# Splitting the part-two setup semaphore, reordering the first loads and clears, and shortening the stacked contraction

A Trainium2 kernel in raw Bass, reviewed for correctness before it was run.

## The reference

~~~python
import numpy as np
import jax
import jax.numpy as jnp
def _softmax(x, axis=-1):
    return jax.nn.softmax(x, axis=axis)
def _gelu(x):
    return jax.nn.gelu(x, approximate=True)
def _silu(x):
    return jax.nn.silu(x)
def _sigmoid(x):
    return jax.nn.sigmoid(x)
def _layernorm(x, axis=-1, eps=1e-05):
    m = jnp.mean(x, axis=axis, keepdims=True)
    v = jnp.var(x, axis=axis, keepdims=True)
    return (x - m) / jnp.sqrt(v + eps)
def _scatter_add(tgt, idx, src, axis=0):
    return tgt.at[idx].add(src)
def _segment_sum(src, seg, n):
    return jax.ops.segment_sum(src, seg, n)
kernel_name = 'mk_sandwich_d1_jaxref_r4_e6cff5'
def setup_inputs(seed: int=0):
    np.random.seed(seed)
    _w = jnp.asarray
    def _L0_attn_setup():
        import math
        import jax, jax.numpy as jnp
        import numpy as np
        A = 256
        H = 16
        HS = A // H
        M = 64
        ITERS = 6
        def split_heads(t):
            B, L, _ = t.shape
            return t.reshape(B, L, H, HS).transpose(0, 2, 1, 3)
        def moore_penrose_pinv(x, num_iter):
            abs_x = jnp.abs(x)
            col = abs_x.sum(axis=-1).max(axis=-1)
            row = abs_x.sum(axis=-2).max(axis=-1)
            z = jnp.swapaxes(x, -1, -2) / (col * row)[..., None, None]
            I = jnp.eye(x.shape[-1], dtype=x.dtype)
            for _ in range(num_iter):
                xz = x @ z
                z = 0.25 * z @ (13.0 * I - xz @ (15.0 * I - xz @ (7.0 * I - xz)))
            return z
        key = jax.random.key(seed)
        ks = jax.random.split(key, 6)
        x = jax.random.normal(ks[0], (4, 1024, A), dtype=jnp.float32)
        s = 1.0 / math.sqrt(A)
        Wk = jax.random.normal(ks[1], (A, A), dtype=jnp.float32) * s
        Wq = jax.random.normal(ks[2], (A, A), dtype=jnp.float32) * s
        Wv = jax.random.normal(ks[3], (A, A), dtype=jnp.float32) * s
        Wo = jax.random.normal(ks[4], (A, A), dtype=jnp.float32) * s
        bo = jnp.zeros((A,), dtype=jnp.float32)
        return {'x': x, 'Wk': Wk, 'Wq': Wq, 'Wv': Wv, 'Wo': Wo, 'bo': bo}
    _L0_attn_in = _L0_attn_setup()
    def _L0_ffn_setup():
        import jax, jax.numpy as jnp
        import numpy as np
        DIM = 256
        def _reference_tuple_inner(x, W_r, W_k, W_v, mu_r, mu_k):
            B, T, C = x.shape
            x_prev = jnp.concatenate([jnp.zeros((B, 1, C), x.dtype), x[:, :-1, :]], axis=1)
            xr = mu_r * x + (1.0 - mu_r) * x_prev
            xk = mu_k * x + (1.0 - mu_k) * x_prev
            r = jax.nn.sigmoid(jnp.einsum('btc,dc->btd', xr, W_r))
            k = jnp.einsum('btc,dc->btd', xk, W_k)
            k_act = jnp.square(jax.nn.relu(k))
            out = r * jnp.einsum('btc,dc->btd', k_act, W_v)
            new_state = x[:, -1, :]
            return (out, new_state)
        key = jax.random.key(seed)
        ks = jax.random.split(key, 6)
        B, T, C = (8, 512, DIM)
        x = jax.random.normal(ks[0], (B, T, C), dtype=jnp.float32)
        s = 1.0 / np.sqrt(C)
        W_r = jax.random.uniform(ks[1], (C, C), jnp.float32, -s, s)
        W_k = jax.random.uniform(ks[2], (C, C), jnp.float32, -s, s)
        W_v = jax.random.uniform(ks[3], (C, C), jnp.float32, -s, s)
        mu_r = jax.random.uniform(ks[4], (C,), jnp.float32)
        mu_k = jax.random.uniform(ks[5], (C,), jnp.float32)
        return {'x': x, 'W_r': W_r, 'W_k': W_k, 'W_v': W_v, 'mu_r': mu_r, 'mu_k': mu_k}
    _L0_ffn_in = _L0_ffn_setup()
    _d = {'L0_attn_x': _L0_attn_in['x'], 'L0_attn_Wk': _L0_attn_in['Wk'], 'L0_attn_Wq': _L0_attn_in['Wq'], 'L0_attn_Wv': _L0_attn_in['Wv'], 'L0_attn_Wo': _L0_attn_in['Wo'], 'L0_attn_bo': _L0_attn_in['bo'], 'L0_ffn_W_r': _L0_ffn_in['W_r'], 'L0_ffn_W_k': _L0_ffn_in['W_k'], 'L0_ffn_W_v': _L0_ffn_in['W_v'], 'L0_ffn_mu_r': _L0_ffn_in['mu_r'], 'L0_ffn_mu_k': _L0_ffn_in['mu_k']}
    _x0 = _d['L0_attn_x']
    _d['L0_attn_x'] = jax.random.normal(jax.random.fold_in(jax.random.key(seed), 1), (8, 2048, 256), dtype=_x0.dtype)
    del _x0
    return _d
def reference(L0_attn_x, L0_attn_Wk, L0_attn_Wq, L0_attn_Wv, L0_attn_Wo, L0_attn_bo, L0_ffn_W_r, L0_ffn_W_k, L0_ffn_W_v, L0_ffn_mu_r, L0_ffn_mu_k):
    def _L0_attn_ref(x, Wk, Wq, Wv, Wo, bo):
        import math
        import jax, jax.numpy as jnp
        import numpy as np
        A = 256
        H = 16
        HS = A // H
        M = 64
        ITERS = 6
        def split_heads(t):
            B, L, _ = t.shape
            return t.reshape(B, L, H, HS).transpose(0, 2, 1, 3)
        def moore_penrose_pinv(x, num_iter):
            abs_x = jnp.abs(x)
            col = abs_x.sum(axis=-1).max(axis=-1)
            row = abs_x.sum(axis=-2).max(axis=-1)
            z = jnp.swapaxes(x, -1, -2) / (col * row)[..., None, None]
            I = jnp.eye(x.shape[-1], dtype=x.dtype)
            for _ in range(num_iter):
                xz = x @ z
                z = 0.25 * z @ (13.0 * I - xz @ (15.0 * I - xz @ (7.0 * I - xz)))
            return z
        B, L, _ = x.shape
        k = split_heads(x @ Wk)
        q = split_heads(x @ Wq)
        v = split_heads(x @ Wv)
        q = q / math.sqrt(HS)
        denom = L // M
        q_l = q.reshape(B, H, M, denom, HS).sum(axis=-2) / denom
        k_l = k.reshape(B, H, M, denom, HS).sum(axis=-2) / denom
        s1 = jax.nn.softmax(jnp.einsum('bhld,bhmd->bhlm', q, k_l), axis=-1)
        s2 = jax.nn.softmax(jnp.einsum('bhmd,bhnd->bhmn', q_l, k_l), axis=-1)
        s3 = jax.nn.softmax(jnp.einsum('bhmd,bhld->bhml', q_l, k), axis=-1)
        z_star = moore_penrose_pinv(s2, ITERS)
        out = s1 @ (z_star @ (s3 @ v))
        out = out.transpose(0, 2, 1, 3).reshape(B, L, A)
        return out @ Wo + bo
    def _L0_ffn_ref(x, W_r, W_k, W_v, mu_r, mu_k):
        import jax, jax.numpy as jnp
        import numpy as np
        DIM = 256
        def _reference_tuple_inner(x, W_r, W_k, W_v, mu_r, mu_k):
            B, T, C = x.shape
            x_prev = jnp.concatenate([jnp.zeros((B, 1, C), x.dtype), x[:, :-1, :]], axis=1)
            xr = mu_r * x + (1.0 - mu_r) * x_prev
            xk = mu_k * x + (1.0 - mu_k) * x_prev
            r = jax.nn.sigmoid(jnp.einsum('btc,dc->btd', xr, W_r))
            k = jnp.einsum('btc,dc->btd', xk, W_k)
            k_act = jnp.square(jax.nn.relu(k))
            out = r * jnp.einsum('btc,dc->btd', k_act, W_v)
            new_state = x[:, -1, :]
            return (out, new_state)
        return _reference_tuple_inner(x, W_r, W_k, W_v, mu_r, mu_k)[0]
    x = L0_attn_x
    x = x + _layernorm(_L0_attn_ref(_layernorm(x, axis=-1), L0_attn_Wk, L0_attn_Wq, L0_attn_Wv, L0_attn_Wo, L0_attn_bo), axis=-1)
    x = x + _layernorm(_L0_ffn_ref(_layernorm(x, axis=-1), L0_ffn_W_r, L0_ffn_W_k, L0_ffn_W_v, L0_ffn_mu_r, L0_ffn_mu_k), axis=-1)
    return x
_drawn_inputs = setup_inputs
def setup_inputs(seed=0):
    import zlib
    import numpy as np
    out = dict(_drawn_inputs(seed))
    spreads = {'L0_attn_bo': (0.0, 0.1)}
    factors = {}
    for name, (base, spread) in spreads.items():
        noise = np.random.default_rng([zlib.crc32(name.encode()), seed]).standard_normal(out[name].shape)
        drawn = base * np.exp(spread * noise) if base else spread * noise
        out[name] = jnp.asarray(drawn.astype(out[name].dtype))
    for name, factor in factors.items():
        out[name] = (out[name] * factor).astype(out[name].dtype)
    return out
~~~

## The kernel before

This version passed the check below.

Parts that the change does not touch are left out, as marked.

~~~python
from contextlib import ExitStack
import concourse.bass as bass
from concourse import mybir
F32 = mybir.dt.float32
F16 = mybir.dt.float16
ALU = mybir.AluOpType
ACT = mybir.ActivationFunctionType
AX = mybir.AxisListType
P = 128
HALF = P // 2
def sandwich(nc, x, Wk, Wq, Wv, Wo, bo, W_r, W_k, W_v, mu_r, mu_k, out):
    B, L, A = x.shape
    H, HS, M, ITERS = 16, 16, 64, 6
    KB = A // P
    HB = H // KB
    PAIRS, PB = H // 2, H // 2 // KB
    CH = 512
    NC, NT = L // CH, CH // P
    DEN = L // M
    TM = P // DEN
    EPS = 1e-5
    QSCALE = HS ** -0.5
    assert HS * HB == P and M == HALF and NC == 4 and NT == 4
    ctx = ExitStack()
    with ctx:
        def sb(name, shape, dt=F32, c=ctx):
            return c.enter_context(nc.sbuf_tensor(name, shape, dt))
        def sem(name):
            return ctx.enter_context(nc.semaphore(name))
        bank = [ctx.enter_context(nc.psum_tensor(f"bank{i}", [P, 512], F32)) for i in range(2)]
        wide = [ctx.enter_context(nc.psum_tensor(f"wide{i}", [P, 1024], F32)) for i in range(2)]
        acc = [ctx.enter_context(nc.psum_tensor(f"acc{i}", [P, 512], F32)) for i in range(2)]
        lm_dram = nc.dram_tensor("landmarks", [B, P, 4 * KB * M], F16).ap()
        zt_dram = nc.dram_tensor("inverse", [B, P, PAIRS * M], F32).ap()
# ... lines 35 to 44 left out
        WS = 16.0
# ... lines 46 to 59 left out
        NCONST = 14
        NW = 7 + 1 + 2
        part1 = ctx.enter_context(ExitStack())
        GR = 4
        ROWS = range(GR)
        NTL = NC * NT
# ... lines 66 to 83 left out
        X = [sb(f"X{s}", [P, PAIRS, M], c=part1) for s in ROWS]
        XT = [sb(f"XT{s}", [P, PAIRS, M], c=part1) for s in ROWS]
# ... lines 86 to 93 left out
        XS, ZS, SS = 64.0, 16.0, 16.0
# ... lines 95 to 119 left out
        STATS = ([("st", 0), ("st", 1)] + [k for s in range(2, GR) for k in (("pw", s - 2), ("st", s))]
# ... lines 121 to 204 left out
                act.wait_ge(self.ln_made, g + 1)
                nc.scalar.activation(self.rstd[c % self.copies][:, :], self.ln[:, :], ACT.Exp,
                                     scale=-0.5).then_inc(self.rstd_made, 1)
            def apply(self, dve, dst, src, g, c):
                dve.wait_ge(self.rstd_made, g + 1)
                k = c % self.copies
                for t in range(NT):
                    ins = nc.vector.tensor_scalar(dst[:, t, :], src[:, t, :], self.mv[k][:, t, 0:1],
                                                  self.rstd[k][:, t:t + 1], ALU.subtract, ALU.mult)
                ins.then_inc(self.applied, 1)
        norm_x = Norm("norm_x", 2)
        norm_y = Norm("norm_y")
        norm_m = Norm("norm_m")
        norm_f = Norm("norm_f")
        setup2 = sem("setup2")
        x_in = [sem(f"x_in{i}") for i in range(2)]
        xhat_read = sem("xhat_read")
        bank_full = [sem(f"bank{i}_full") for i in range(2)]
        bank_drained = [sem(f"bank{i}_drained") for i in range(2)]
        wide_full = [sem(f"wide{i}_full") for i in range(2)]
        wide_drained = [sem(f"wide{i}_drained") for i in range(2)]
        acc_full = [sem(f"acc{i}_full") for i in range(2)]
        acc_drained = [sem(f"acc{i}_drained") for i in range(2)]
        x_hi = sem("x_hi")
        q_hi = sem("q_hi")
        k_hi = sem("k_hi")
        m3_max = sem("m3_max")
        q_bd_in = sem("q_bd_in")
        kA_bd_in = sem("kA_bd_in")
        kE_bd_in = sem("kE_bd_in")
        k_stack_in = sem("k_stack_in")
        q_stack_in = sem("q_stack_in")
        NKS = 3 * 4
# ... lines 238 to 256 left out
        NEXT = ("X", "XA", "R", "A", "B1", "B2", "C1", "C2", "M", "F")
        PRO = [("X", 0), ("X", 1), ("XA", 0), ("R", 0), ("XA", 1), ("A", 0), ("X", 2), ("B1", 0), ("R", 1),
# ... lines 259 to 262 left out
        BODY = [("W", 0), ("D", 0), ("E", 0), ("V", 0), ("X", 0), ("H", 0), ("D", 1), ("O", 0), ("XA", 0),
# ... lines 264 to 273 left out
        LAST = [k for k in BODY if k[0] not in NEXT]
        USES = {"X": (0, 0, 0), "R": (1, 0, 0), "A": (2, 0, 1), "B1": (0, 1, 0), "B2": (0, 1, 0),
# ... lines 276 to 313 left out
        def _(sp):
# ... lines 315 to 322 left out
            with sp.Fori(0, B // GR) as i:
                for s in ROWS:
                    n = i * GR + s
                    sp.wait_ge(p_pooled, i * GR + max(s + 1 - NX1, 0))
                    hold(sp)
                    sp.dma_start(x1in[s % NX1][:, :, :], x[bass.ds(n, 1)].rearrange("a (t p) n -> p (a t) n", p=P))\
                        .then_inc(p_in[s], 16)
                for s in ROWS:
                    n = i * GR + s
                    sp.wait_ge(p_dve, of(dve_steps, i, "lmlo", s))
                    hold(sp)
                    sp.dma_start(lm_dram[bass.ds(n, 1)].rearrange("a p n -> p (a n)"),
                                 lm16[s][:, :, :, :].rearrange("p a k m -> p (a k m)")).then_inc(lm_out, 16)
            sp.wait_ge(lm_out, 16 * B)
            sp.wait_ge(zt_out, 16 * B)
            sp.wait_ge(p_pe, len(pe_steps) * B // GR)
            sp.wait_ge(setup2, 8)
            def load_q(b):
                load_bd(q_bd, False, 0, b, q_bd_in)
                src = lm_dram[bass.ds(b, 1)].rearrange("a p (t w k m) -> p (a t) w k m", t=2, w=2, k=KB)
                for slot, t in enumerate((0, 1, 0)):
                    for h in range(HB):
                        q, j = h // 2, h % 2
                        r = slice(32 * slot + HS * j, 32 * slot + HS * (j + 1))
                        sp.dma_start(q_stack[r, q::PB, j * M:(j + 1) * M],
                                     src[h * HS:(h + 1) * HS, t, 0, :, :]).then_inc(q_stack_in, 16)
            def load_bd(dst, lo, key, b, done):
                n = 2 if lo else 1
                src = lm_dram[bass.ds(b, 1)].rearrange("a p (t w k m) -> p (a t) w k m", t=2, w=2, k=KB)
                for h in range(HB):
                    r = slice(h * HS, (h + 1) * HS)
                    for t in range(n):
                        sp.dma_start(dst[r, t, :, h, :], src[r, t, key, :, :]).then_inc(done, 16)
            def load_x(b, c):
                if not (isinstance(b, int) and c < 2):
                    sp.wait_ge(norm_x.applied, b * NC + c - 1)
                    hold(sp)
                src = x[bass.ds(b, 1), c * CH:(c + 1) * CH, :].rearrange("a (t p) n -> p (a t) n", p=P)
                sp.dma_start(xin[c % 2][:, :, :], src).then_inc(x_in[c % 2], 16)
            def stage_X(at, b, c):
                if c == 0:
                    if not isinstance(b, int):
                        sp.wait_ge(m3_max, b)
                        hold(sp)
                    load_bd(kA_bd, False, 1, b, kA_bd_in)
                    if isinstance(b, int):
                        load_q(b)
                if isinstance(b, int):
                    load_x(b, c)
            def stage_XA(at, b, c):
                if not isinstance(b, int) and c < 2:
                    load_x(b, c + 2)
            def stage_B1(at, b, c):
                for k in range(KB):
                    sp.wait_ge(acc_drained[k], at["A", c].acc + 1)
                hold(sp)
                for slot, src in enumerate((kh, kh, kl)):
                    for q in range(PB):
                        sp.dma_start(k_stack[32 * slot:32 * slot + 32, q::PB, c * CH:(c + 1) * CH],
                                     src[32 * q:32 * q + 32, :, :]).then_inc(k_stack_in, 16)
            def stage_F(at, b, c):
                if c:
                    return
                if not isinstance(b, int):
                    sp.wait_ge(k_bd_free, b)
                    sp.wait_ge(zt_free, b)
                    hold(sp)
                load_bd(kE_bd, True, 1, b, kE_bd_in)
                sp.dma_start(zt[:, :, :].rearrange("p a m -> p (a m)"),
                             zt_dram[bass.ds(b, 1)].rearrange("a p n -> p (a n)")).then_inc(zt_in, 16)
            def stage_W(at, b, c):
                if not isinstance(b, int):
                    load_x(b + 1, 0)
                    load_x(b + 1, 1)
                    sp.wait_ge(q_bd_free, b + 1)
                    hold(sp)
                    load_q(b + 1)
            def stage_E(at, b, c):
                sp.wait_ge(xm_made, b * NC + c)
                hold(sp)
                src = x[bass.ds(b, 1), c * CH:(c + 1) * CH, :].rearrange("a (t p) n -> p (a t) n", p=P)
                sp.dma_start(xres[:, :, :], src).then_inc(res_in[c % 2], 16)
            def stage_GA(at, b, c):
                sp.wait_ge(fin_made, b * NC + c + 1)
                hold(sp)
                dst = out[bass.ds(b, 1), c * CH:(c + 1) * CH, :].rearrange("a (t p) n -> p (a t) n", p=P)
                sp.dma_start(dst, ob[c % 2][:, :, :]).then_inc(fin_out[c % 2], 16)
            part2_program(sp, {"X": stage_X, "B1": stage_B1, "XA": stage_XA, "F": stage_F, "W": stage_W,
                               "E": stage_E, "GA": stage_GA})
            for i in range(2):
                sp.wait_ge(fin_out[i], 16 * B * NC // 2)
        @block.gpsimd
        def _(pool):
# ... lines 416 to 420 left out
            g.memset(neg_sel[:, :, :], 0.0).then_inc(const_made, 1)
            pool.wait_ge(const_made, 5)
            g.affine_select(out=ident[:, :], in_=ident[:, :], compare_op=ALU.not_equal, fill=1.0, base=0,
                            pattern=[[-1, P]], channel_multiplier=1).then_inc(const_made, 1)
            o = M - TM
            g.affine_select(out=pool_w[:, :], in_=pool_w[:, :], compare_op=ALU.is_ge, fill=0.0, base=DEN * o,
                            pattern=[[-DEN, 2 * M - TM]], channel_multiplier=1).then_inc(const_made, 1)
            pool.wait_ge(const_made, 7)
            g.affine_select(out=pool_w[:, :], in_=pool_w[:, :], compare_op=ALU.is_ge, fill=0.0,
                            base=DEN - 1 - DEN * o, pattern=[[DEN, 2 * M - TM]],
                            channel_multiplier=-1).then_inc(const_made, 1)
            g.affine_select(out=head_mask[:, :], in_=head_mask[:, :], compare_op=ALU.is_ge, fill=0.0, base=0,
                            pattern=[[-HS, HB]], channel_multiplier=1).then_inc(const_made, 1)
            pool.wait_ge(const_made, 9)
            g.affine_select(out=head_mask[:, :], in_=head_mask[:, :], compare_op=ALU.is_ge, fill=0.0,
                            base=HS - 1, pattern=[[HS, HB]], channel_multiplier=-1).then_inc(const_made, 1)
            op = ones_pair[:, :].rearrange("p (h d) -> p h d", h=2)
            g.affine_select(out=op, in_=op, compare_op=ALU.is_ge, fill=0.0, base=0,
                            pattern=[[-M, 2], [0, HS]], channel_multiplier=1).then_inc(const_made, 1)
            pool.wait_ge(const_made, 11)
            g.affine_select(out=op, in_=op, compare_op=ALU.is_ge, fill=0.0, base=M - 1,
                            pattern=[[M, 2], [0, HS]], channel_multiplier=-1).then_inc(const_made, 1)
            ns = neg_sel[:, :, :].rearrange("k p (j m) -> k p j m", j=2)
            g.affine_select(out=ns, in_=ns, compare_op=ALU.not_equal, fill=-1.0, base=0,
                            pattern=[[-2, PAIRS], [-1, 2], [0, M]], channel_multiplier=1).then_inc(const_made, 1)
            pool.wait_ge(const_made, 6)
            g.tensor_tensor(eye[:, :], ident[:, 0:M], ident[:, M:P], ALU.add).then_inc(const_made, 1)
            for s in ROWS:
                for t in (XT_bd, ST_bd, ZT_bd):
                    g.memset(t[s][:, :, :, :], 0.0).then_inc(p_zero, 1)
            pool.wait_ge(p_pe, len(pe_steps) * B // GR)
            pool.wait_ge(p_dve, len(dve_steps) * B // GR)
            pool.wait_ge(lm_out, 16 * B)
            pool.wait_ge(zt_out, 16 * B)
            g.memset(q_bd[:, :, :, :, :], 0.0).then_inc(setup2, 1)
            g.memset(kA_bd[:, :, :, :, :], 0.0).then_inc(setup2, 1)
            g.memset(kE_bd[:, :, :, :, :], 0.0).then_inc(setup2, 1)
            g.memset(wbd[:, :, :, :], 0.0).then_inc(setup2, 1)
            g.memset(q_stack[:, :, :], 0.0).then_inc(setup2, 1)
            pool.wait_ge(setup2, 5)
            g.memset(k_stack[3 * 32:P, :, :], 0.0).then_inc(setup2, 1)
            pool.wait_ge(setup2, 6)
            g.memset(k_stack[3 * 32:3 * 32 + 1, :, :], 1.0).then_inc(setup2, 1)
            pool.wait_ge(setup2, 7)
            g.memset(m1T[:, :], 0.0).then_inc(setup2, 1)
            g.memset(vv[:, :, :, HS:HS + 1], 1.0).then_inc(setup2, 1)
            def stage_OA(at, b, c):
                n = b * NC + c
                pool.wait_ge(res_in[c % 2], 16 * (b * 2 + c // 2 + 1))
                pool.wait_ge(norm_y.applied, n + 1)
                pool.wait_ge(fin_made, b * NC + max(c - 2, 0))
                g.tensor_tensor(xm[c % 3][:, :, :], yy[:, :, :], xres[:, :, :],
                                ALU.add).then_inc(xm_made, 1)
            def stage_T(at, b, c):
                u, n = at["T", c].bank, b * NC + c
                pool.wait_ge(xk_made, n)
                pool.wait_ge(carry, n + 1)
                for k in range(KB):
                    pool.wait_ge(bank_drained[k], u + 1)
                g.tensor_tensor(xkT[:, :, :], x2T[:, :, 1:CH + 1], x2T[:, :, 0:CH],
                                ALU.subtract).then_inc(dx_made, 1)
            def stage_GA(at, b, c):
                pool.wait_ge(norm_f.applied, b * NC + c + 1)
                g.tensor_tensor(ob[c % 2][:, :, :], ob[c % 2][:, :, :], xm[c % 3][:, :, :],
                                ALU.add).then_inc(fin_made, 1)
            part2_program(pool, {"OA": stage_OA, "T": stage_T, "GA": stage_GA})
        @block.scalar
        def _(act):
# ... lines 489 to 497 left out
            with act.Fori(0, B // GR) as i:
                for s in ROWS:
                    act.wait_ge(p_dve, of(dve_steps, i, "mv", s))
                    sc.activation(ln1[s][:, :], mv1[s][:, :, 1], ACT.Ln, bias=EPS).then_inc(p_act, 1)
                    act.wait_ge(p_act, of(act_steps, i, "ln", s))
                    sc.activation(rstd1[s][:, :], ln1[s][:, :], ACT.Exp, scale=-0.5).then_inc(p_act, 1)
                for s in ROWS:
                    act.wait_ge(p_pe, of(pe_steps, i, "lT", s))
                    sc.activation(xlT[s][:, :, :], pb[s][1][:, 0:KB * M].rearrange("p (k m) -> p k m", k=KB),
                                  ACT.Copy).then_inc(p_act, 1)
                for s in ROWS:
                    act.wait_ge(p_pe, of(pe_steps, i, "qk", s))
                    qk = pb[s][0][:, 0:2 * KB * M].rearrange("p (a k m) -> p a k m", a=2, k=KB)
                    sc.activation(qlT[s][:, 0, :, :], qk[:, 0, :, :], ACT.Copy, scale=QSCALE).then_inc(p_act, 1)
                    sc.activation(qlT[s][:, 1, :, :], qk[:, 1, :, :], ACT.Copy).then_inc(p_act, 1)
                    act.wait_ge(p_act, of(act_steps, i, "kl", s))
                    act.wait_ge(lm_out, 16 * GR * i)
                    sc.activation(lm16[s][:, 0:2, :, :], qlT[s][:, :, :, :], ACT.Copy).then_inc(p_act, 1)
                for s in ROWS:
                    act.wait_ge(p_dve, of(dve_steps, i, "shift", s))
                    sc.activation(X[s][:, :, :], X[s][:, :, :], ACT.Exp).then_inc(p_act, 1)
                for s in ROWS:
                    act.wait_ge(p_pe, of(pe_steps, i, "XT", s))
                    sc.activation(XT[s][:, :, :], pm(pb[s][0]), ACT.Copy).then_inc(p_act, 1)
                    act.wait_ge(p_act, of(act_steps, i, "XT", s))
                    sc.activation(ST_d[s][:, :, 0, :], XT[s][:, :, :], ACT.Copy, scale=XS).then_inc(p_act, 1)
                for s in ROWS:
                    act.wait_ge(p_dve, of(dve_steps, i, "gXT", s))
                    sc.activation(Z_d[s][:, :, 0, :], XT[s][:, :, :], ACT.Copy, scale=ZS).then_inc(p_act, 1)
                    sc.activation(ZT_d[s][:, :, 0, :], X[s][:, :, :], ACT.Copy, scale=ZS).then_inc(p_act, 1)
                def high(name, it, s, dst, src, scale):
                    act.wait_ge(p_pe, of(pe_steps, i, name, it, s))
                    sc.activation(dst[s][:, :, 0, :], pm(src), ACT.Copy, scale=scale).then_inc(p_act, 1)
                for it in range(ITERS):
                    for s in ROWS:
                        high("S", it, s, ST_d, pb[s][0], SS / (XS * ZS))
                    if it < ITERS - 1:
                        for s in ROWS:
                            if it == 0:
                                act.wait_ge(p_dve, of(dve_steps, i, "ZTlo", s))
                            else:
                                act.wait_ge(p_dve, of(dve_steps, i, "ZTlo", it - 1, s))
                            act.wait_ge(p_zero, 3 * GR)
                            for j in range(2):
                                r = slice(j * HALF, (j + 1) * HALF)
                                ins = sc.activation(ZT_bd[s][r, :, :, j * M:(j + 1) * M], ZT_d[s][r, :, :, :], ACT.Copy)
                            ins.then_inc(p_act, 1)
                    for s in ROWS:
                        high("T2", it, s, ST_d, pb[s][1], -1.0 / SS)
# ... lines 547 to 552 left out
                for s in ROWS:
                    n = i * GR + s
                    act.wait_ge(p_dve, of(dve_steps, i, "ZTlo", ITERS - 1, s))
                    hold(act)
                    act.dma_start(zt_dram[bass.ds(n, 1)].rearrange("a p n -> p (a n)"),
                                  X[s][:, :, :].rearrange("p a m -> p (a m)")).then_inc(zt_out, 16)
            act.wait_ge(p_pe, len(pe_steps) * B // GR)
            act.wait_ge(p_dve, len(dve_steps) * B // GR)
            act.wait_ge(lm_out, 16 * B)
            act.wait_ge(zt_out, 16 * B)
# ... lines 563 to 587 left out
            def stage_F(at, b, c):
                u = at["F", 0].wide
                for t in range(c * NT, (c + 1) * NT):
                    act.wait_ge(wide_full[t % 2], u + t // 2 + 1)
                    if t >= 2:
                        act.wait_ge(e3_read, b * (NC * NT - 1) + t - 1)
                    sc.activation(e3[t % 2][:, :], wide[t % 2][:, :], ACT.Exp).then_inc(wide_drained[t % 2], 1)
            def stage_W(at, b, c):
                a = at["W", 0].acc
                for k in range(KB):
                    act.wait_ge(acc_full[k], a + 1)
                    sc.activation(uT[:, k * P:(k + 1) * P], acc[k][:, 0:P], ACT.Copy).then_inc(acc_drained[k], 1)
            def stage_V(at, b, c):
                u = at["V", 0].bank
                for j in range(2):
                    r = slice(j * HALF, (j + 1) * HALF)
                    act.wait_ge(bank_full[j], u + 1)
                    act.wait_ge(setup2, 8)
                    sc.activation(wbd[r, :, j, :], bank[j][r, 0:PAIRS * HS].rearrange("p (a d) -> p a d", a=PAIRS),
                                  ACT.Copy).then_inc(bank_drained[j], 1)
            def stage_D(at, b, c):
                u = at["D", c]
                for j in range(2):
                    act.wait_ge(bank_full[j], u.bank + 1)
                    sc.activation(m1T[0:H, j * 256:(j + 1) * 256], bank[j][0:H, 0:256],
                                  ACT.Copy).then_inc(bank_drained[j], 1)
            def stage_E(at, b, c):
                u = at["E", c]
                for j in range(PAIRS // 2):
                    act.wait_ge(wide_full[j % 2], u.wide + j // 2 + 1)
                    sc.activation(p1[:, 2 * j:2 * j + 2, :], wide[j % 2][:, :].rearrange("p (a n) -> p a n", a=2),
                                  ACT.Exp).then_inc(wide_drained[j % 2], 1)
            def stage_H(at, b, c):
# ... lines 621 to 631 left out
            def stage_T(at, b, c):
                u, n = at["T", c].bank, b * NC + c
                act.wait_ge(carry, n + 1)
                for k in range(KB):
                    act.wait_ge(bank_full[k], u + 1)
                    sc.activation(x2T[:, k, 1:CH + 1], bank[k][:, :], ACT.Copy).then_inc(bank_drained[k], 1)
            def stage_G1(at, b, c):
                u, n = at["G1", c].bank, b * NC + c
# ... lines 640 to 667 left out
        def _(dve):
# ... lines 669 to 682 left out
            with dve.Fori(0, B // GR) as i:
                def done(*k):
                    dve.wait_ge(p_dve, of(dve_steps, i, *k))
                for name, s in STATS:
                    if name == "pw":
                        dve.wait_ge(p_act, of(act_steps, i, "rstd", s))
                        if s >= 2:
                            dve.wait_ge(p_pooled, i * GR + s - 1)
                        v.tensor_tensor(pw[s % 2][:, :].rearrange("p (t c) -> p t c", t=NTL)[:, :, 0:TM],
                                        pool_w[:, M - TM:M].unsqueeze(1).to_broadcast([P, NTL, TM]),
# ... lines 693 to 704 left out
                for s in ROWS:
                    dve.wait_ge(p_pooled, i * GR + s + 1)
                    v.bn_stats(stl[s][:, :], pb[s][0][0:M, 0:A]).then_inc(p_dve, 1)
                    done("stl", s)
# ... lines 709 to 713 left out
                for s in ROWS:
                    dve.wait_ge(p_act, of(act_steps, i, "lm", s))
                    v.tensor_tensor(lm16[s][:, 2:4, :, :], qlT[s][:, :, :, :], lm16[s][:, 0:2, :, :],
                                    ALU.subtract).then_inc(p_dve, 1)
# ... lines 718 to 724 left out
                for s in ROWS:
                    dve.wait_ge(p_pe, of(pe_steps, i, "logits", s))
                    dve.wait_ge(zt_out, 16 * GR * i)
                    v.tensor_reduce(mx[s][:, :], pm(pb[s][1]), AX.X, ALU.max).then_inc(p_dve, 1)
                    done("max", s)
                    v.tensor_tensor(X[s][:, :, :], pm(pb[s][1]), mx[s][:, :].unsqueeze(2).to_broadcast(full),
                                    ALU.subtract).then_inc(p_dve, 1)
                for s in ROWS:
                    dve.wait_ge(p_act, of(act_steps, i, "exp", s))
                    v.tensor_reduce(rsum1[s][:, :], X[s][:, :, :], AX.X, ALU.add).then_inc(p_dve, 1)
                    done("sum", s)
# ... lines 736 to 741 left out
                def low(hi_key, dst, src, scale):
                    dve.wait_ge(p_act, of(act_steps, i, *hi_key))
                    v.scalar_tensor_tensor(out=dst[:, :, 1, :], in0=src, scalar=scale, in1=dst[:, :, 0, :],
                                           op0=ALU.mult, op1=ALU.subtract).then_inc(p_dve, 1)
                def blocks(lo_key, dst, src):
                    dve.wait_ge(p_zero, 3 * GR)
                    done(*lo_key)
                    for j in range(2):
# ... lines 750 to 752 left out
                for s in ROWS:
                    dve.wait_ge(p_act, of(act_steps, i, "XT", s))
                    v.tensor_reduce(rc1[s][:, 1, :], XT[s][:, :, :], AX.X, ALU.add).then_inc(p_dve, 1)
                    low(("XThi", s), ST_d[s], XT[s][:, :, :], XS)
# ... lines 757 to 778 left out
                for it in range(ITERS):
# ... lines 780 to 787 left out
                    for s in ROWS:
# ... lines 789 to 791 left out
                        else:
                            dve.wait_ge(p_pe, of(pe_steps, i, "ZT", it, s))
                            v.tensor_scalar(X[s][:, :, :], pm(pb[s][0]), 0.25 / (SS * ZS), None,
                                            ALU.mult).then_inc(p_dve, 1)
            dve.wait_ge(p_act, len(act_steps) * B // GR)
            dve.wait_ge(p_pe, len(pe_steps) * B // GR)
            dve.wait_ge(lm_out, 16 * B)
            dve.wait_ge(zt_out, 16 * B)
# ... lines 800 to 822 left out
            def row_maxima(at, b, c, half):
                u = at[f"B{half + 1}", c]
                for j in (2 * half, 2 * half + 1):
                    dve.wait_ge(wide_full[j % 2], u.wide + 1)
                    v.tensor_reduce(m3[:, 2 * j:2 * j + 2, c], wide[j % 2][:, :].rearrange("p (a n) -> p a n", a=2),
                                    AX.X, ALU.max).then_inc(wide_drained[j % 2], 1)
            def token_maxima(at, b, c, half):
                u = at[f"C{half + 1}", c]
                for t in (2 * half, 2 * half + 1):
                    dve.wait_ge(wide_full[t % 2], u.wide + 1)
                    v.tensor_reduce(m1[:, c * NT + t, :], wide[t % 2][:, :].rearrange("p (h m) -> p h m", h=H),
                                    AX.X, ALU.max).then_inc(wide_drained[t % 2], 1)
            def stage_M(at, b, c):
                u = at["M", 0]
                dve.wait_ge(wide_drained[1], u.wide)
                v.tensor_reduce(m3m[:, :], m3[:, :, :], AX.X, ALU.max).then_inc(m3_max, 1)
                dve.wait_ge(setup2, 9)
                for k in range(KB):
                    dve.wait_ge(bank_full[k], u.bank + 1)
                    v.tensor_scalar(q_stack[3 * 32:P, k * PB:(k + 1) * PB, :],
                                    bank[k][3 * 32:P, :].rearrange("p (a n) -> p a n", a=PB), -1.0, None,
                                    ALU.mult).then_inc(bank_drained[k], 1)
            def stage_W(at, b, c):
                u = at["W", 0].bank
                for k in range(KB):
                    dve.wait_ge(bank_full[k], u + 1)
                    sums = bank[k][:, 0:P].rearrange("p (a r) -> p a r", a=PB)
                    v.reciprocal(rr3[:, k * PB:(k + 1) * PB], sums[:, :, HS]).then_inc(rr_made, 1)
                for k in range(KB):
                    sums = bank[k][:, 0:P].rearrange("p (a r) -> p a r", a=PB)
                    dve.wait_ge(rr_made, KB * b + k + 1)
                    v.tensor_tensor(un[:, k * PB:(k + 1) * PB, :], sums[:, :, 0:HS],
# ... lines 855 to 882 left out
            def stage_TA(at, b, c):
# ... lines 884 to 891 left out
                if c < NC - 1:
                    v.tensor_copy(x2T[:, :, 0:1], x2T[:, :, CH:CH + 1]).then_inc(carry, 1)
                else:
                    v.memset(x2T[:, :, 0:1], 0.0).then_inc(carry, 1)
# ... lines 896 to 919 left out
        def _(pe):
# ... lines 921 to 948 left out
            with pe.Fori(0, B // GR) as i:
                for s in ROWS:
                    pe.wait_ge(p_dve, of(dve_steps, i, "pw", s))
                    for t in range(NTL):
                        ins = mm(pb[s][0][0:M, 0:A], pw[s % 2][:, t * M:(t + 1) * M], x1in[s % NX1][:, t, :],
                                 start=(t == 0), stop=(t == NTL - 1))
                    ins.then_inc(p_pooled, 1)
                for s in ROWS:
                    pe.wait_ge(p_dve, of(dve_steps, i, "xl", s))
                    hold(pe)
                    for k in range(KB):
# ... lines 960 to 990 left out
                for it in range(ITERS):
                    for s in ROWS:
                        key = ("ZTlo", s) if it == 0 else ("ZTlo", it - 1, s)
                        pe.wait_ge(p_dve, of(dve_steps, i, *key))
                        product(pb[s][0], XT_bd[s], Z_d[s]).then_inc(p_pe, 1)
                    for s in ROWS:
                        pe.wait_ge(p_dve, of(dve_steps, i, "Sbd", it, s))
                        product(pb[s][1], ST_bd[s], ST_d[s],
                                [(lambda a: ident16[:, :], eye15[:, :]),
                                 (lambda a: ST_bd[s][:, a, 0, :], eye7[:, :]),
                                 (lambda a: ST_bd[s][:, a, 1, :], eye7[:, :])]).then_inc(p_pe, 1)
                    for s in ROWS:
                        pe.wait_ge(p_dve, of(dve_steps, i, "T2lo", it, s))
                        product(pb[s][0], ST_bd[s], ST_d[s],
                                [(lambda a: ident16[:, :], eye13[:, :])]).then_inc(p_pe, 1)
                    for s in ROWS:
                        pe.wait_ge(p_dve, of(dve_steps, i, "T3bd", it, s))
                        if it < ITERS - 1:
                            pe.wait_ge(p_act, of(act_steps, i, "ZTbd", it, s))
                            product(pb[s][1], ZT_bd[s], ST_d[s]).then_inc(p_pe, 1)
                        product(pb[s][0], ST_bd[s], ZT_d[s]).then_inc(p_pe, 1)
            pe.wait_ge(p_act, len(act_steps) * B // GR)
            pe.wait_ge(p_dve, len(dve_steps) * B // GR)
            pe.wait_ge(w16_lo, 3)
            TERMS = [(k, wt, xt) for k in range(KB) for wt, xt in ((0, 0), (0, 1), (1, 0))]
# ... lines 1016 to 1045 left out
            def row_maxima(at, b, c, half):
# ... lines 1047 to 1050 left out
                if c == 0:
                    pe.wait_ge(q_bd_in, 16 * HB * (b + 1))
                for j in (2 * half, 2 * half + 1):
                    pe.wait_ge(wide_drained[j % 2], u.wide)
                    for a in range(2):
                        k, q = (2 * j + a) // PB, (2 * j + a) % PB
# ... lines 1057 to 1060 left out
            def token_maxima(at, b, c, half):
# ... lines 1062 to 1066 left out
                for t in (2 * half, 2 * half + 1):
                    pe.wait_ge(wide_drained[t % 2], u.wide)
                    tok = slice(c * CH + t * P, c * CH + (t + 1) * P)
                    for k in range(KB):
# ... lines 1071 to 1073 left out
            def stage_M(at, b, c):
                u = at["M", 0]
                for j in range(2):
                    pe.wait_ge(bank_drained[j], u.bank)
                    pe.wait_ge(wide_drained[j], u.wide)
                    pe.wait_ge(acc_drained[j], u.acc)
                pe.wait_ge(m3_max, b + 1)
# ... lines 1081 to 1086 left out
            def stage_F(at, b, c):
                u = at["F", 0]
                NTL = NC * NT
                def sums(t):
                    pe.wait_ge(wide_drained[t % 2], u.wide + t // 2 + 1)
                    if t == 0:
                        for j in range(2):
# ... lines 1094 to 1098 left out
                                h = 2 * (k * PB + q) + j
                                ins = mm(acc[k][32 * q:32 * q + HS + 1, j * M:(j + 1) * M], vv[:, t, h, :],
                                         e3[t % 2][:, h * M:(h + 1) * M], start=(first and j == 0), stop=last,
                                         skip_group_check=True)
                                if last and k == 1 and j == 0 and q == 0:
                                    ins.then_inc(q_bd_free, 1)
                        if last:
                            ins.then_inc(acc_full[k], 1)
                    if not last:
                        ins.then_inc(e3_read, 1)
                if c == 0:
                    for k in range(KB):
                        pe.wait_ge(bank_drained[k], at["M", 0].bank + 1)
                    pe.wait_ge(q_stack_in, 16 * 3 * HB * (b + 1))
                    pe.wait_ge(k_stack_in, 16 * NKS * NC * (b + 1))
                for t in range(c * NT, (c + 1) * NT):
                    pe.wait_ge(wide_drained[t % 2], u.wide + t // 2)
                    tok = slice(t * P, (t + 1) * P)
                    for a in range(PAIRS):
                        ins = mm(wide[t % 2][:, a * P:(a + 1) * P], k_stack[:, a, tok], q_stack[:, a, :],
                                 start=True, stop=True)
                    ins.then_inc(wide_full[t % 2], 1)
                    if t:
                        sums(t - 1)
                if c == NC - 1:
                    sums(NTL - 1)
            def stage_W(at, b, c):
                u, a0 = at["W", 0].bank, at["W", 0].acc
                for k in range(KB):
                    pe.wait_ge(acc_drained[k], a0 + 1)
                    pe.wait_ge(bank_drained[k], u)
                    ins = tr(bank[k][:, 0:P], uT[:, k * P:(k + 1) * P], ident[:, :])
                    ins.then_inc(bank_full[k], 1)
            def stage_V(at, b, c):
                u, w = at["V", 0].bank, at["W", 0].bank + 1
# ... lines 1134 to 1150 left out
            def stage_E(at, b, c):
# ... lines 1152 to 1157 left out
                for j in range(PAIRS // 2):
                    pe.wait_ge(wide_drained[j % 2], u.wide + j // 2)
                    for i2 in range(2):
                        a = 2 * j + i2
# ... lines 1162 to 1250 left out
_INS = ["L0_attn_x", "L0_attn_Wk", "L0_attn_Wq", "L0_attn_Wv", "L0_attn_Wo", "L0_attn_bo", "L0_ffn_W_r",
        "L0_ffn_W_k", "L0_ffn_W_v", "L0_ffn_mu_r", "L0_ffn_mu_k"]
def kernel(**inputs):
# ... lines 1254 to 1258 left out
    for name in _INS:
        a = np.ascontiguousarray(inputs[name])
        arrays[f"in_{name}"] = a
        args.append(nc.dram_tensor(f"in_{name}", a.shape, mybir.dt.from_np(a.dtype), kind="ExternalInput").ap())
    shape = inputs["L0_attn_x"].shape
    args.append(nc.dram_tensor("out", shape, F32, kind="ExternalOutput").ap())
# ... lines 1265 to 1267 left out
~~~

## The change

The hand-over from the landmark phase to the token phase made SP wait for eight GpSimd memsets before it could load anything. The change gives each group of clears its own semaphore (`bd_cleared`, `stack_cleared`, `ones_set`, and a shorter `setup2`), so that the first x tiles load at once and each consumer waits only for the clear it needs. The s3 logits matmul now contracts over the 97 rows that carry data, so `k_stack[97:128]` need not be zeroed. The long ones-row memset is cut into four chunks at the end of the GpSimd setup.

~~~diff
--- before.py
+++ after.py
@@ -216,8 +216,12 @@
         norm_y = Norm("norm_y")
         norm_m = Norm("norm_m")
         norm_f = Norm("norm_f")
         setup2 = sem("setup2")
+        bd_cleared = sem("bd_cleared")
+        stack_cleared = sem("stack_cleared")
+        ones_set = sem("ones_set")
+        KS = 3 * 32 + 1
         x_in = [sem(f"x_in{i}") for i in range(2)]
         xhat_read = sem("xhat_read")
         bank_full = [sem(f"bank{i}_full") for i in range(2)]
         bank_drained = [sem(f"bank{i}_drained") for i in range(2)]
@@ -335,11 +339,11 @@
                                  lm16[s][:, :, :, :].rearrange("p a k m -> p (a k m)")).then_inc(lm_out, 16)
             sp.wait_ge(lm_out, 16 * B)
             sp.wait_ge(zt_out, 16 * B)
             sp.wait_ge(p_pe, len(pe_steps) * B // GR)
-            sp.wait_ge(setup2, 8)
-            def load_q(b):
-                load_bd(q_bd, False, 0, b, q_bd_in)
+            sp.wait_ge(p_dve, len(dve_steps) * B // GR)
+            sp.wait_ge(p_act, len(act_steps) * B // GR)
+            def load_q_stack(b):
                 src = lm_dram[bass.ds(b, 1)].rearrange("a p (t w k m) -> p (a t) w k m", t=2, w=2, k=KB)
                 for slot, t in enumerate((0, 1, 0)):
                     for h in range(HB):
                         q, j = h // 2, h % 2
@@ -363,12 +367,15 @@
                 if c == 0:
                     if not isinstance(b, int):
                         sp.wait_ge(m3_max, b)
                         hold(sp)
+                    else:
+                        load_x(b, 0)
+                        load_x(b, 1)
+                        sp.wait_ge(bd_cleared, 2)
+                        load_bd(q_bd, False, 0, b, q_bd_in)
                     load_bd(kA_bd, False, 1, b, kA_bd_in)
-                    if isinstance(b, int):
-                        load_q(b)
-                if isinstance(b, int):
+                elif isinstance(b, int) and c >= 2:
                     load_x(b, c)
             def stage_XA(at, b, c):
                 if not isinstance(b, int) and c < 2:
                     load_x(b, c + 2)
@@ -379,15 +386,20 @@
                 for slot, src in enumerate((kh, kh, kl)):
                     for q in range(PB):
                         sp.dma_start(k_stack[32 * slot:32 * slot + 32, q::PB, c * CH:(c + 1) * CH],
                                      src[32 * q:32 * q + 32, :, :]).then_inc(k_stack_in, 16)
+                if c == 1 and isinstance(b, int):
+                    sp.wait_ge(stack_cleared, 1)
+                    load_q_stack(b)
             def stage_F(at, b, c):
                 if c:
                     return
                 if not isinstance(b, int):
                     sp.wait_ge(k_bd_free, b)
                     sp.wait_ge(zt_free, b)
                     hold(sp)
+                else:
+                    sp.wait_ge(setup2, 3)
                 load_bd(kE_bd, True, 1, b, kE_bd_in)
                 sp.dma_start(zt[:, :, :].rearrange("p a m -> p (a m)"),
                              zt_dram[bass.ds(b, 1)].rearrange("a p n -> p (a n)")).then_inc(zt_in, 16)
             def stage_W(at, b, c):
@@ -395,9 +407,10 @@
                     load_x(b + 1, 0)
                     load_x(b + 1, 1)
                     sp.wait_ge(q_bd_free, b + 1)
                     hold(sp)
-                    load_q(b + 1)
+                    load_bd(q_bd, False, 0, b + 1, q_bd_in)
+                    load_q_stack(b + 1)
             def stage_E(at, b, c):
                 sp.wait_ge(xm_made, b * NC + c)
                 hold(sp)
                 src = x[bass.ds(b, 1), c * CH:(c + 1) * CH, :].rearrange("a (t p) n -> p (a t) n", p=P)
@@ -451,20 +464,18 @@
             pool.wait_ge(p_pe, len(pe_steps) * B // GR)
             pool.wait_ge(p_dve, len(dve_steps) * B // GR)
             pool.wait_ge(lm_out, 16 * B)
             pool.wait_ge(zt_out, 16 * B)
-            g.memset(q_bd[:, :, :, :, :], 0.0).then_inc(setup2, 1)
-            g.memset(kA_bd[:, :, :, :, :], 0.0).then_inc(setup2, 1)
+            g.memset(q_bd[:, :, :, :, :], 0.0).then_inc(bd_cleared, 1)
+            g.memset(kA_bd[:, :, :, :, :], 0.0).then_inc(bd_cleared, 1)
+            g.memset(q_stack[:, :, :], 0.0).then_inc(stack_cleared, 1)
+            g.memset(vv[:, :, :, HS:HS + 1], 1.0).then_inc(setup2, 1)
             g.memset(kE_bd[:, :, :, :, :], 0.0).then_inc(setup2, 1)
             g.memset(wbd[:, :, :, :], 0.0).then_inc(setup2, 1)
-            g.memset(q_stack[:, :, :], 0.0).then_inc(setup2, 1)
-            pool.wait_ge(setup2, 5)
-            g.memset(k_stack[3 * 32:P, :, :], 0.0).then_inc(setup2, 1)
-            pool.wait_ge(setup2, 6)
-            g.memset(k_stack[3 * 32:3 * 32 + 1, :, :], 1.0).then_inc(setup2, 1)
-            pool.wait_ge(setup2, 7)
             g.memset(m1T[:, :], 0.0).then_inc(setup2, 1)
-            g.memset(vv[:, :, :, HS:HS + 1], 1.0).then_inc(setup2, 1)
+            for c in range(NC):
+                pool.wait_ge(stack_cleared, 1)
+                g.memset(k_stack[KS - 1:KS, :, c * CH:(c + 1) * CH], 1.0).then_inc(ones_set, 1)
             def stage_OA(at, b, c):
                 n = b * NC + c
                 pool.wait_ge(res_in[c % 2], 16 * (b * 2 + c // 2 + 1))
                 pool.wait_ge(norm_y.applied, n + 1)
@@ -601,9 +612,9 @@
                 u = at["V", 0].bank
                 for j in range(2):
                     r = slice(j * HALF, (j + 1) * HALF)
                     act.wait_ge(bank_full[j], u + 1)
-                    act.wait_ge(setup2, 8)
+                    act.wait_ge(setup2, 4)
                     sc.activation(wbd[r, :, j, :], bank[j][r, 0:PAIRS * HS].rearrange("p (a d) -> p a d", a=PAIRS),
                                   ACT.Copy).then_inc(bank_drained[j], 1)
             def stage_D(at, b, c):
                 u = at["D", c]
@@ -835,9 +846,9 @@
             def stage_M(at, b, c):
                 u = at["M", 0]
                 dve.wait_ge(wide_drained[1], u.wide)
                 v.tensor_reduce(m3m[:, :], m3[:, :, :], AX.X, ALU.max).then_inc(m3_max, 1)
-                dve.wait_ge(setup2, 9)
+                dve.wait_ge(stack_cleared, 1)
                 for k in range(KB):
                     dve.wait_ge(bank_full[k], u.bank + 1)
                     v.tensor_scalar(q_stack[3 * 32:P, k * PB:(k + 1) * PB, :],
                                     bank[k][3 * 32:P, :].rearrange("p (a n) -> p a n", a=PB), -1.0, None,
@@ -1110,13 +1121,15 @@
                     for k in range(KB):
                         pe.wait_ge(bank_drained[k], at["M", 0].bank + 1)
                     pe.wait_ge(q_stack_in, 16 * 3 * HB * (b + 1))
                     pe.wait_ge(k_stack_in, 16 * NKS * NC * (b + 1))
+                    pe.wait_ge(ones_set, NC)
+                    pe.wait_ge(setup2, 4)
                 for t in range(c * NT, (c + 1) * NT):
                     pe.wait_ge(wide_drained[t % 2], u.wide + t // 2)
                     tok = slice(t * P, (t + 1) * P)
                     for a in range(PAIRS):
-                        ins = mm(wide[t % 2][:, a * P:(a + 1) * P], k_stack[:, a, tok], q_stack[:, a, :],
+                        ins = mm(wide[t % 2][:, a * P:(a + 1) * P], k_stack[0:KS, a, tok], q_stack[0:KS, a, :],
                                  start=True, stop=True)
                     ins.then_inc(wide_full[t % 2], 1)
                     if t:
                         sums(t - 1)
~~~

## The check

The check is the build for the chip, then a run in the instruction-level simulator with its race detector on. The run must end, and the outputs must be finite and agree with the reference within bounds. The ways it can end:

A. it passes
B. a data race: two accesses to the same memory (SBUF, PSUM or DRAM) that nothing orders, a PSUM bank conflict among them
C. a semaphore race: a wait that different increments can meet, or an increment or clear that is not ordered with a wait and can change what the wait sees
D. deadlock or hang: instructions wait on each other for ever, whether the build finds the cycle, the simulator stops, or the run times out
E. NaN or inf turns up in an output or on the way
F. wrong values: finite, but they differ from the reference by more than the check allows
G. a read of memory that was never written or still holds another tile's data, or an access out of bounds
H. the build refuses the kernel: no space, an operand or instruction that the hardware rules do not allow, or a check of the builder such as low-precision accumulation
I. the chip stops the program with an error

## The review, before the run

The riskiest part is the removal of `sp.wait_ge(setup2, 8)`. It used to order every GpSimd clear but the `vv` memset before all token-phase work. Each cleared tensor now needs its own path.

**Cleared buffers, writer to consumer**
- `q_bd`, `kA_bd`: two increments. SP runs `sp.wait_ge(bd_cleared, 2)` before both prologue `load_bd` calls, and PE then waits on the DMA semaphores. Safe.
- `q_stack`: one memset of all 128 partitions. SP waits `stack_cleared` 1 before `load_q_stack(b)`, and DVE `stage_M` waits `stack_cleared` 1 before writing rows 96:128. The DMAs touch rows 0:96 only. Safe.
- `setup2` order is now `vv`=1, `kE_bd`=2, `wbd`=3, `m1T`=4.
- `kE_bd`: the prologue `stage_F` waits 3, and 2 would be enough. Safe.
- `wbd`: ACT `stage_V` waits 4. Safe.
- `vv` ones: PE waits `setup2` 4 before `sums` reads them.
- `m1T`: ACT `stage_D` has no wait of its own and runs before `stage_V` in `BODY`. The path is `setup2` 4, PE at F chunk 0, a later PE D matmul, `bank_full`, then the ACT write. The prologue F precedes D in PE program order, so this closes.
- `k_stack` row 96: four chunks cover L=2048, and PE waits `ones_set` for NC=4. The B1 DMAs write rows 0:96 and may overlap the memset in time, but on disjoint partitions.

**Phase-one memory reused**
- `load_x(b, 0)` and `load_x(b, 1)` now start before the clears. SP waits `lm_out`, `zt_out`, `p_pe`, and now `p_dve` and `p_act` at their full totals. DVE already waits the same `p_act` total, so the count is reachable.
- GpSimd's `p_zero` memsets are covered through DVE's `p_zero` waits.
- The memsets keep their old guards, and no allocation moved.

**Counts**
- `q_stack_in`: 3·HB DMAs for batch 0 in B1 chunk 1, then 3·HB in W for batch b+1. PE's `16 * 3 * HB * (b + 1)` still matches.
- `q_bd_in`: HB DMAs per batch, one call in the prologue and one per W.
- `x_in`: chunks 0 and 1 at X0, chunks 2 and 3 at their own X stages behind `norm_x.applied`. Each chunk loads once, and the loop path is unchanged.
- Constant waits inside the loop are harmless because these semaphores are never cleared.

**Deadlock**: GpSimd's clears depend only on phase one and on `stack_cleared`, which it raises itself. SP's new waits depend only on GpSimd and on the phase-one totals of DVE and ACT, so there is no cycle. All visible waits on `setup2` are at most 4. A hidden wait for 8 or 9 would hang, but every one shown was converted.

**Semaphore order**: SP's wait for 3 of 4 relies on GpSimd increments arriving in order. The Trainium skill's "GPSIMD Engine Reference" warns that consecutive Pool instructions are no barrier between cores. However, the passing version had the same pattern: a wait for 8 with `m1T` and `vv` issued back to back as 8 and 9. `kE_bd` is second, and a wait for 3 leaves one spare.

**Uninitialised rows**: `k_stack[97:128]` is no longer written. Both operands are sliced `[0:KS]` with KS=97, so those rows are never read. Rows 0:96 come from the slot DMAs and row 96 from the ones. The old rows 97:128 multiplied zeros, so the result is the same. Both slices start at partition 0 and have equal length, which is a legal contraction.

**`vv`**: the ones column is not ordered against writes of columns 0:HS. That was already so before, since SP waited 8 and `vv` was the ninth. The bytes are disjoint.

**Missing `hold(sp)`** after the new prologue waits: the old wait for 8 was also followed directly by static-address DMAs.

Least trust: the thinned `setup2` chain, namely SP's intermediate wait for 3 and `m1T` being ordered only through PE's wait at F. Both close by the lines above.

A 0.86, B 0.05, C 0.03, D 0.02, E 0.005, F 0.01, G 0.01, H 0.01, I 0.005

Forecast: A.

## The result

The version failed with a data race.

~~~text
RaceCondition: Serialization hazard (Pool instruction with Q7 core 6 writing SBUF partitions 96-111 then Pool instruction with Q7 core 0 writing SBUF partitions 96-111): the earlier instruction is Pool instruction #38 and engine Pool is only synchronized with Pool instructions through #34 when the current instruction issues; two Q7 cores both reading, or both writing, the same 16 SBUF partitions at the same time can corrupt data and hang the Pool engine (seen on trn2 hardware). Make the Pool engine wait for the earlier instruction's completion before it issues the current one.
Earlier instruction:
I-708 :  PL Memset out=[dt.float16@m1T_set:[[512, 128], [1, 512]]] mode=Const constant=0  update:S[setup2]++1
Current instruction:
I-710 :  PL Memset wait:S[stack_cleared]>=1 out=[dt.float16@k_stack_set+1572864:[[16384, 1], [2048, 8], [1, 512]]] mode=Const constant=15360  update:S[ones_set]++1
~~~

## The repair

A later version passed the same check. Against the failing version:

~~~diff
--- before.py
+++ after.py
@@ -466,20 +466,24 @@
             pool.wait_ge(lm_out, 16 * B)
             pool.wait_ge(zt_out, 16 * B)
             g.memset(q_bd[:, :, :, :, :], 0.0).then_inc(bd_cleared, 1)
             g.memset(kA_bd[:, :, :, :, :], 0.0).then_inc(bd_cleared, 1)
             g.memset(q_stack[:, :, :], 0.0).then_inc(stack_cleared, 1)
             g.memset(vv[:, :, :, HS:HS + 1], 1.0).then_inc(setup2, 1)
             g.memset(kE_bd[:, :, :, :, :], 0.0).then_inc(setup2, 1)
             g.memset(wbd[:, :, :, :], 0.0).then_inc(setup2, 1)
             g.memset(m1T[:, :], 0.0).then_inc(setup2, 1)
+            pool.wait_ge(bd_cleared, 2)
+            pool.wait_ge(stack_cleared, 1)
+            pool.wait_ge(setup2, 4)
             for c in range(NC):
-                pool.wait_ge(stack_cleared, 1)
+                if c:
+                    pool.wait_ge(ones_set, c)
                 g.memset(k_stack[KS - 1:KS, :, c * CH:(c + 1) * CH], 1.0).then_inc(ones_set, 1)
             def stage_OA(at, b, c):
                 n = b * NC + c
                 pool.wait_ge(res_in[c % 2], 16 * (b * 2 + c // 2 + 1))
                 pool.wait_ge(norm_y.applied, n + 1)
                 pool.wait_ge(fin_made, b * NC + max(c - 2, 0))
                 g.tensor_tensor(xm[c % 3][:, :, :], yy[:, :, :], xres[:, :, :],
                                 ALU.add).then_inc(xm_made, 1)
             def stage_T(at, b, c):
~~~

## Why

The fault is in the tail of the GpSimd setup. The change removed three waits that GpSimd made on its own work, and the one-row memset lost its order against the full-height memsets issued just before it.

**What the message names.** The earlier instruction is I-708, the clear of `m1T`: 128 partitions, updating `setup2`. The current one is I-710, with constant 15360 (0x3C00, fp16 1.0). Its offset is 1572864 = 96 × 16384, and a row of `k_stack` is 8 × 2048 = 16384 elements. It therefore starts at partition 96, column 0, which is chunk `c = 0` of `g.memset(k_stack[KS - 1:KS, :, c * CH:(c + 1) * CH], 1.0)`.

**Who writes the partitions.** The tool puts core 6 on partitions 96-111 for the 128-partition memset and core 0 on them for the memset that starts at partition 96. The two tensors share no bytes. The hazard is two Q7 cores writing the same 16 SBUF partitions at once, wherever in those partitions they write.

**What ordered them.** Only `pool.wait_ge(stack_cleared, 1)`. The Pool instructions in code order are `q_bd`, `kA_bd`, `q_stack`, `vv`, `kE_bd`, `wbd`, `m1T`. If each memset is one Pool instruction, counting back from `m1T` at #38 makes `q_stack` #34. That is exactly the tool's "only synchronized with Pool instructions through #34". Numbers 35 to 38 (`vv`, `kE_bd`, `wbd`, `m1T`) may still be running when the ones row starts. Program order does not help: the Trainium skill's "GPSIMD Engine Reference" says a core starts its next instruction while other cores may still be writing the previous one.

**Why the version before passed.** `pool.wait_ge(setup2, 5)` stood before the memset of `k_stack[3 * 32:P, :, :]`, after five full-height clears. `pool.wait_ge(setup2, 6)` stood before the ones row. `pool.wait_ge(setup2, 7)` stood between the ones row and the full-height `m1T`. Each memset that starts at partition 96 was thereby fenced on both sides.

**The repair.** The line that removes the reported conflict is `pool.wait_ge(setup2, 4)` ahead of the loop. Four increments are all that `setup2` ever gets, so the wait holds until `vv`, `kE_bd`, `wbd` and `m1T` have all completed. This is a real order on completion, so it cures the hazard and does not just quiet the checker.

`pool.wait_ge(stack_cleared, 1)` was there already and has moved out of the loop. `pool.wait_ge(bd_cleared, 2)` covers the first two clears, which the message already counts as synchronized ("through #34"). `pool.wait_ge(ones_set, c)` puts the four chunks in sequence. All four have the same start partition and height, so they presumably fall to the same core, and the message complains only of two different cores.

No run shows whether `setup2` 4 alone, without those lines, would pass: not run.

The repair leaves the rest of the change alone: the SP load order, the split semaphores, the wait values on PE, ACT and DVE, and the contraction over 97 rows. That version passed, so none of these is the fault under this check.

The evidence does not settle the general rule by which a Pool instruction with a non-zero start partition is dealt out to cores. Only this case is shown.

## On a chip

The tool says that such overlaps "can corrupt data and hang the Pool engine (seen on trn2 hardware)", so harm on a chip is possible when the cores do overlap in time. This rests on the tool message. The Trainium skill's "GPSIMD Engine Reference" supports only the part that consecutive Pool instructions do not hold the cores back; nothing shown ran this kernel on a chip.

## The review in hindsight

The review missed the fault and gave B 0.05. It had the right warning in hand, that consecutive Pool instructions are "no barrier between cores", and used it only for the order of semaphore increments. It then closed the point with "the passing version had the same pattern". That holds for the increments SP waits on, but not for the ones row: the passing version had `pool.wait_ge(setup2, 6)` before it and the new one does not.

"The memsets keep their old guards" holds for the waits on phase one. It does not extend to `setup2` 5, 6 and 7, which the diff deletes. For row 96 the review checked the consumer ("PE waits `ones_set` for NC=4") and disjoint bytes against the DMAs, and never compared the memset with the other Pool instructions in flight.

The clue in the code was that two of the deleted waits have no shared bytes to explain them: 5 stands between `q_stack` and `k_stack`, 7 between `k_stack` and `m1T`. What they fence off is the pair of memsets starting at partition 96 among memsets over all partitions. That core 0 serves such an instruction could not be read from the pages, which give partitions 96-111 to core 6 for ordinary work. The deleted self-waits were enough to raise the doubt.

One smaller slip: "a wait for 3 leaves one spare" does not hold if increments could arrive out of order, since `vv`, `wbd` and `m1T` alone make three.

## What to carry to other kernels

When a change removes a wait that GpSimd makes on its own semaphore, find out what it fenced before calling it redundant, even where the instructions on its two sides share no bytes. A Pool instruction that starts at a partition other than 0 can, as at partition 96 here, be served by another Q7 core than the one that serves those partitions in a full-height instruction, so look for a completion wait between it and every Pool instruction, before or after it, that may still be running on those partitions. In splitting one counting semaphore into several, list for each instruction which earlier ones its new wait still covers.
